# Attention values of tokens 512 to 1023: new PSUM placement and interleaving with the softmax units

A Trainium2 kernel in raw Bass, reviewed for correctness before it was run.

## The reference

~~~python
import numpy as np
import jax
import jax.numpy as jnp
def _softmax(x, axis=-1):
    return jax.nn.softmax(x, axis=axis)
def _gelu(x):
    return jax.nn.gelu(x, approximate=True)
def _silu(x):
    return jax.nn.silu(x)
def _sigmoid(x):
    return jax.nn.sigmoid(x)
def _layernorm(x, axis=-1, eps=1e-05):
    m = jnp.mean(x, axis=axis, keepdims=True)
    v = jnp.var(x, axis=axis, keepdims=True)
    return (x - m) / jnp.sqrt(v + eps)
def _scatter_add(tgt, idx, src, axis=0):
    return tgt.at[idx].add(src)
def _segment_sum(src, seg, n):
    return jax.ops.segment_sum(src, seg, n)
kernel_name = 'mk_conv_attn_hybrid_d2_conv_nchw384_r2_3d1904'
def setup_inputs(seed: int=0):
    np.random.seed(seed)
    _w = jnp.asarray
    def _rec_inputs():
        import jax
        import jax.numpy as jnp
        _gk = jax.random.key(seed)
        x = -0.0002221 + 1 * jax.random.normal(jax.random.fold_in(_gk, 1), (16, 192, 32, 32), jnp.float32)
        return x
    x = _rec_inputs()
    def _L0_conv_setup():
        import jax, jax.numpy as jnp
        import numpy as np
        B, C, S, NH = (16, 192, 32, 8)
        HC = C // NH
        EPS = 1e-05
        def _dwconv(x, w, b):
            y = jax.lax.conv_general_dilated(x, w, window_strides=(1, 1), padding='SAME', feature_group_count=x.shape[1], dimension_numbers=('NCHW', 'OIHW', 'NCHW'))
            return y + b[None, :, None, None]
        def _proj(xn, wp, bp, wd, bd):
            b_, c_, s1, s2 = xn.shape
            xh = xn.reshape(b_, NH, HC, s1, s2)
            y = jnp.einsum('bhcij,hoc->bhoij', xh, wp) + bp[None, :, :, None, None]
            y = _dwconv(y.reshape(b_, c_, s1, s2), wd, bd).reshape(b_, NH, HC, s1, s2)
            return jnp.transpose(y, (0, 1, 4, 3, 2)).reshape(b_, NH, s2 * s1, HC)
        key = jax.random.key(seed)
        ks = jax.random.split(key, 10)
        sc = 0.05
        n = lambda k, shape: jax.random.normal(k, shape, jnp.float32) * sc
        return {'x': jax.random.normal(ks[0], (B, C, S, S), jnp.float32), 'ln_g': jnp.ones((C, S, S), jnp.float32), 'ln_b': jnp.zeros((C, S, S), jnp.float32), 'wq_p': n(ks[1], (NH, HC, HC)), 'bq_p': jnp.zeros((NH, HC), jnp.float32), 'wq_d': n(ks[2], (C, 1, 3, 3)), 'bq_d': jnp.zeros((C,), jnp.float32), 'wk_p': n(ks[3], (NH, HC, HC)), 'bk_p': jnp.zeros((NH, HC), jnp.float32), 'wk_d': n(ks[4], (C, 1, 3, 3)), 'bk_d': jnp.zeros((C,), jnp.float32), 'wv_p': n(ks[5], (NH, HC, HC)), 'bv_p': jnp.zeros((NH, HC), jnp.float32), 'wv_d': n(ks[6], (C, 1, 3, 3)), 'bv_d': jnp.zeros((C,), jnp.float32), 'alpha': jnp.ones((NH,), jnp.float32), 'w_f': n(ks[7], (C, C)), 'b_f': jnp.zeros((C,), jnp.float32)}
    _L0_conv_all = _L0_conv_setup()
    _L0_conv_in = {k: v for k, v in _L0_conv_all.items() if k in ('ln_g', 'ln_b', 'wq_p', 'bq_p', 'wq_d', 'bq_d', 'wk_p', 'bk_p', 'wk_d', 'bk_d', 'wv_p', 'bv_p', 'wv_d', 'bv_d', 'alpha', 'w_f', 'b_f')}
    del _L0_conv_all
    def _L1_attn_setup():
        import jax, jax.numpy as jnp
        import numpy as np
        B, T, C = (64, 128, 192)
        H, HS = (6, 32)
        key = jax.random.key(seed)
        k1, k2, k3, k4 = jax.random.split(key, 4)
        scale_qkv = (1.0 / C) ** 0.5
        scale_proj = (1.0 / (H * HS)) ** 0.5
        return {'x': jax.random.normal(k1, (B, T, C), dtype=jnp.float32), 'W_qkv': jax.random.normal(k2, (3 * H * HS, C), dtype=jnp.float32) * scale_qkv, 'W_proj': jax.random.normal(k3, (C, H * HS), dtype=jnp.float32) * scale_proj, 'b_proj': jax.random.normal(k4, (C,), dtype=jnp.float32) * 0.01}
    _L1_attn_all = _L1_attn_setup()
    _L1_attn_in = {k: v for k, v in _L1_attn_all.items() if k in ('W_qkv', 'W_proj', 'b_proj')}
    del _L1_attn_all
    def _L1_ffn_setup():
        import jax, jax.numpy as jnp
        import numpy as np
        NUM_EXPERTS = 4
        TOP_K = 2
        DIM = 192
        HID = 4 * DIM
        key = jax.random.key(seed)
        ks = jax.random.split(key, 5)
        B, S = (16, 1024)
        scale_in = 1.0 / np.sqrt(DIM)
        scale_hid = 1.0 / np.sqrt(HID)
        return {'x': jax.random.normal(ks[0], (B, S, DIM), dtype=jnp.float32), 'gate_w': jax.random.normal(ks[1], (DIM, NUM_EXPERTS), dtype=jnp.float32) * scale_in, 'gate_b': jnp.zeros((NUM_EXPERTS,), dtype=jnp.float32), 'w1': jax.random.normal(ks[2], (NUM_EXPERTS, DIM, HID), dtype=jnp.float32) * scale_in, 'b1': jnp.zeros((NUM_EXPERTS, HID), dtype=jnp.float32), 'w2': jax.random.normal(ks[3], (NUM_EXPERTS, HID, DIM), dtype=jnp.float32) * scale_hid, 'b2': jnp.zeros((NUM_EXPERTS, DIM), dtype=jnp.float32)}
    _L1_ffn_all = _L1_ffn_setup()
    _L1_ffn_in = {k: v for k, v in _L1_ffn_all.items() if k in ('gate_w', 'gate_b', 'w1', 'b1', 'w2', 'b2')}
    del _L1_ffn_all
    return {'x': x, 'L0_conv_ln_g': _L0_conv_in['ln_g'], 'L0_conv_ln_b': _L0_conv_in['ln_b'], 'L0_conv_wq_p': _L0_conv_in['wq_p'], 'L0_conv_bq_p': _L0_conv_in['bq_p'], 'L0_conv_wq_d': _L0_conv_in['wq_d'], 'L0_conv_bq_d': _L0_conv_in['bq_d'], 'L0_conv_wk_p': _L0_conv_in['wk_p'], 'L0_conv_bk_p': _L0_conv_in['bk_p'], 'L0_conv_wk_d': _L0_conv_in['wk_d'], 'L0_conv_bk_d': _L0_conv_in['bk_d'], 'L0_conv_wv_p': _L0_conv_in['wv_p'], 'L0_conv_bv_p': _L0_conv_in['bv_p'], 'L0_conv_wv_d': _L0_conv_in['wv_d'], 'L0_conv_bv_d': _L0_conv_in['bv_d'], 'L0_conv_alpha': _L0_conv_in['alpha'], 'L0_conv_w_f': _L0_conv_in['w_f'], 'L0_conv_b_f': _L0_conv_in['b_f'], 'L1_attn_W_qkv': _L1_attn_in['W_qkv'], 'L1_attn_W_proj': _L1_attn_in['W_proj'], 'L1_attn_b_proj': _L1_attn_in['b_proj'], 'L1_ffn_gate_w': _L1_ffn_in['gate_w'], 'L1_ffn_gate_b': _L1_ffn_in['gate_b'], 'L1_ffn_w1': _L1_ffn_in['w1'], 'L1_ffn_b1': _L1_ffn_in['b1'], 'L1_ffn_w2': _L1_ffn_in['w2'], 'L1_ffn_b2': _L1_ffn_in['b2']}
def reference(x, L0_conv_ln_g, L0_conv_ln_b, L0_conv_wq_p, L0_conv_bq_p, L0_conv_wq_d, L0_conv_bq_d, L0_conv_wk_p, L0_conv_bk_p, L0_conv_wk_d, L0_conv_bk_d, L0_conv_wv_p, L0_conv_bv_p, L0_conv_wv_d, L0_conv_bv_d, L0_conv_alpha, L0_conv_w_f, L0_conv_b_f, L1_attn_W_qkv, L1_attn_W_proj, L1_attn_b_proj, L1_ffn_gate_w, L1_ffn_gate_b, L1_ffn_w1, L1_ffn_b1, L1_ffn_w2, L1_ffn_b2):
    import jax
    import jax.numpy as jnp
    def _L0_conv_ref(x, ln_g, ln_b, wq_p, bq_p, wq_d, bq_d, wk_p, bk_p, wk_d, bk_d, wv_p, bv_p, wv_d, bv_d, alpha, w_f, b_f):
        import jax, jax.numpy as jnp
        import numpy as np
        B, C, S, NH = (16, 192, 32, 8)
        HC = C // NH
        EPS = 1e-05
        def _dwconv(x, w, b):
            y = jax.lax.conv_general_dilated(x, w, window_strides=(1, 1), padding='SAME', feature_group_count=x.shape[1], dimension_numbers=('NCHW', 'OIHW', 'NCHW'))
            return y + b[None, :, None, None]
        def _proj(xn, wp, bp, wd, bd):
            b_, c_, s1, s2 = xn.shape
            xh = xn.reshape(b_, NH, HC, s1, s2)
            y = jnp.einsum('bhcij,hoc->bhoij', xh, wp) + bp[None, :, :, None, None]
            y = _dwconv(y.reshape(b_, c_, s1, s2), wd, bd).reshape(b_, NH, HC, s1, s2)
            return jnp.transpose(y, (0, 1, 4, 3, 2)).reshape(b_, NH, s2 * s1, HC)
        mu = jnp.mean(x, axis=(1, 2, 3), keepdims=True)
        var = jnp.mean((x - mu) ** 2, axis=(1, 2, 3), keepdims=True)
        xn = (x - mu) * jax.lax.rsqrt(var + EPS) * ln_g + ln_b
        Q = _proj(xn, wq_p, bq_p, wq_d, bq_d)
        K = _proj(xn, wk_p, bk_p, wk_d, bk_d)
        V = _proj(xn, wv_p, bv_p, wv_d, bv_d)
        logits = jnp.einsum('bhnc,bhnd->bhcd', K, Q) / alpha[None, :, None, None]
        attn = jax.nn.softmax(logits, axis=-1)
        out = jnp.einsum('bhnc,bhcd->bhnd', V, attn)
        b_, _, _, s = x.shape
        out = out.reshape(b_, NH, s, s, HC)
        out = jnp.transpose(out, (0, 1, 4, 3, 2)).reshape(b_, C, s, s)
        return jnp.einsum('bcij,oc->boij', out, w_f) + b_f[None, :, None, None] + xn
    def _L1_attn_ref(x, W_qkv, W_proj, b_proj):
        import jax, jax.numpy as jnp
        import numpy as np
        B, T, C = (64, 128, 192)
        H, HS = (6, 32)
        Bq, Tq, Cq = x.shape
        qkv = jnp.einsum('btc,fc->btf', x, W_qkv)
        qkv = qkv.reshape(Bq, Tq, H, 3, HS)
        k = qkv[..., 0, :]
        q = qkv[..., 1, :]
        v = qkv[..., 2, :]
        scale = HS ** (-0.5)
        wei = jnp.einsum('bqhd,bkhd->bhqk', q, k) * scale
        causal = jnp.tril(jnp.ones((Tq, Tq), dtype=bool))
        wei = jnp.where(causal[None, None], wei, -jnp.inf)
        wei = jax.nn.softmax(wei, axis=-1)
        out = jnp.einsum('bhqk,bkhd->bqhd', wei, v).reshape(Bq, Tq, H * HS)
        out = jnp.einsum('btf,cf->btc', out, W_proj) + b_proj
        out = jnp.einsum('btf,cf->btc', out, W_proj) + b_proj
        return out
    def _L1_ffn_ref(x, gate_w, gate_b, w1, b1, w2, b2):
        import jax, jax.numpy as jnp
        import numpy as np
        NUM_EXPERTS = 4
        TOP_K = 2
        DIM = 192
        HID = 4 * DIM
        scores = jnp.einsum('bsd,de->bse', x, gate_w) + gate_b
        probs = jax.nn.softmax(scores, axis=-1)
        topk_vals, topk_idx = jax.lax.top_k(probs, TOP_K)
        mask = jnp.sum(jax.nn.one_hot(topk_idx, NUM_EXPERTS, dtype=probs.dtype), axis=-2)
        masked = probs * mask
        masked = masked / (jnp.sum(masked, axis=-1, keepdims=True) + 1e-09)
        h = jax.nn.gelu(jnp.einsum('bsd,edh->ebsh', x, w1) + b1[:, None, None, :], approximate=False)
        y = jnp.einsum('ebsh,ehd->ebsd', h, w2) + b2[:, None, None, :]
        out = jnp.einsum('bse,ebsd->bsd', masked, y)
        return out
    def _gn(v, G=32, eps=1e-05):
        B_, C_, H_, W_ = v.shape
        g = v.reshape(B_, G, C_ // G, H_, W_)
        m = jnp.mean(g, axis=(2, 3, 4), keepdims=True)
        s = jnp.var(g, axis=(2, 3, 4), keepdims=True)
        return ((g - m) / jnp.sqrt(s + eps)).reshape(v.shape)
    def _ln_c(v, eps=1e-06):
        m = jnp.mean(v, axis=1, keepdims=True)
        s = jnp.var(v, axis=1, keepdims=True)
        return (v - m) / jnp.sqrt(s + eps)
    def _ln_t(v, eps=1e-05):
        m = jnp.mean(v, axis=-1, keepdims=True)
        s = jnp.var(v, axis=-1, keepdims=True)
        return (v - m) / jnp.sqrt(s + eps)
    def _to_tokens(v):
        B_, C_, H_, W_ = v.shape
        return v.reshape(B_, C_, H_ * W_).transpose(0, 2, 1)
    def _from_tokens(t, like):
        B_, C_, H_, W_ = like.shape
        return t.transpose(0, 2, 1).reshape(B_, C_, H_, W_)
    x = _L0_conv_ref(x, L0_conv_ln_g, L0_conv_ln_b, L0_conv_wq_p, L0_conv_bq_p, L0_conv_wq_d, L0_conv_bq_d, L0_conv_wk_p, L0_conv_bk_p, L0_conv_wk_d, L0_conv_bk_d, L0_conv_wv_p, L0_conv_bv_p, L0_conv_wv_d, L0_conv_bv_d, L0_conv_alpha, L0_conv_w_f, L0_conv_b_f)
    t = _to_tokens(x)
    t = t + _L1_attn_ref(_ln_t(t), L1_attn_W_qkv, L1_attn_W_proj, L1_attn_b_proj)
    t = t + _L1_ffn_ref(_ln_t(t), L1_ffn_gate_w, L1_ffn_gate_b, L1_ffn_w1, L1_ffn_b1, L1_ffn_w2, L1_ffn_b2)
    x = _from_tokens(t, x)
    return x
_drawn_inputs = setup_inputs
def setup_inputs(seed=0):
    import zlib
    import numpy as np
    out = dict(_drawn_inputs(seed))
    spreads = {'L0_conv_ln_g': (1.0, 0.2),
     'L0_conv_ln_b': (0.0, 0.1),
     'L0_conv_bq_p': (0.0, 0.1),
     'L0_conv_bq_d': (0.0, 0.1),
     'L0_conv_bk_p': (0.0, 0.1),
     'L0_conv_bk_d': (0.0, 0.1),
     'L0_conv_bv_p': (0.0, 0.1),
     'L0_conv_bv_d': (0.0, 0.1),
     'L0_conv_alpha': (1.0, 0.6),
     'L0_conv_b_f': (0.0, 0.1),
     'L1_ffn_gate_b': (0.0, 0.1),
     'L1_ffn_b1': (0.0, 0.1),
     'L1_ffn_b2': (0.0, 0.1)}
    factors = {'L0_conv_wq_p': 3.902, 'L0_conv_wk_p': 5.529}
    for name, (base, spread) in spreads.items():
        noise = np.random.default_rng([zlib.crc32(name.encode()), seed]).standard_normal(out[name].shape)
        drawn = base * np.exp(spread * noise) if base else spread * noise
        out[name] = jnp.asarray(drawn.astype(out[name].dtype))
    for name, factor in factors.items():
        out[name] = (out[name] * factor).astype(out[name].dtype)
    return out
~~~

## The kernel before

This version passed the check below.

Parts that the change does not touch are left out, as marked.

~~~python
from contextlib import ExitStack
import concourse.bass as bass
from concourse import mybir
F32 = mybir.dt.float32
F32R = mybir.dt.float32r
BF16 = mybir.dt.bfloat16
I32 = mybir.dt.int32
U32 = mybir.dt.uint32
ALU = mybir.AluOpType
ACT = mybir.ActivationFunctionType
AX = mybir.AxisListType.X
NEG = -3.0e38
P = 128
BANK = 512
def hybrid_block_kernel(nc, x, ln_g, ln_b, conv_w, conv_bias_row, conv_taps, conv_bias, alpha_rows, w_f_t, b_f,
                        w_qkv_a, w_qkv_b, w_proj, w_proj_t, b_proj, gate_w_a, gate_w_b, gate_b, w1_a, w1_b, b1_t,
                        w2, b2, out):
    B, C, SH, SW = x.shape
    N = SH * SW
    NC = N // P
    HALF = C // 2
    NH, HC = conv_w.shape[1], conv_w.shape[0]
    HPH = NH // 2
    CM = conv_w.shape[2]
    PW = SW + 2
    XP = 1160
    SL = SH * PW
    TAPS = [3 * dy + dx for dy in range(3) for dx in range(3)]
    SHIFT = [PW * dy + dx for dy in range(3) for dx in range(3)]
    STACKS = [TAPS[:5], TAPS[5:]]
    KROWS = [(HC + 1) * len(s) for s in STACKS]
    H, D = 6, C // 6
    PAIR_GROUPS = 3
    SCALE = float(D) ** -0.5
    E = gate_w_a.shape[1]
    HID = w1_a.shape[1] // E
    J = HID // P
    CB = C - P
    CE = C + E
    QC = N // BANK
    TPC = BANK // P
    PAIRS = NH // 2
    W = 32
    ROUNDS = [(kind, n) for f in range(2) for kind, n in (("pair", 2 * f), ("pair", 2 * f + 1), ("values", f))]
    NR = len(ROUNDS)
    assert (N, C, CB, QC, HC * NH) == (1024, 192, 64, 2, C) and KROWS[0] <= P
    NBLK = 2 * B * N // BANK + E - 1
    OPENED = 2 * N // BANK
    NT = NBLK * J
    W1L = HID
    WL = 4 * W1L + J * 2 * C
    BL = J + C
    scratch = nc.dram_tensor("padded_scratch", [C, XP], F32, kind="Internal").ap()
    inside_taps = nc.dram_tensor("inside_taps", [len(TAPS), SL], F32, kind="Internal").ap()
    routed = nc.dram_tensor("routed_rows", [NBLK * BANK, C], F32, kind="Internal").ap()
    answers = nc.dram_tensor("expert_rows", [NBLK * BANK, C], F32, kind="Internal").ap()
    zero_rows = nc.dram_tensor("zero_rows", [BANK, C], F32, kind="Internal").ap()
    tokens = nc.dram_tensor("token_rows", [B, P, NC, C], F32, kind="Internal").ap()
    with ExitStack() as ctx:
# ... lines 60 to 79 left out
        RING = 4 * 2 * SL
# ... lines 81 to 88 left out
        U = place[0]
        wconv = [sb(f"wconv{s}", [P, NH, 3 * W]) for s in range(2)]
        wb_all = at("wb_all", [P, E, BL], F32, U)
        TAB = U + size([P, E, BL], F32)
# ... lines 93 to 138 left out
        xn = at("xn", [HALF, 2, N], F32, place[0])
        v_sb = at("v_sb", [P, NC, C], F32, place[0])
        norm_sb = at("norm_sb", [P, 2 * P], F32, place[0] + 4 * NC * C)
        aT = at("aT", [P, 2 * P], F32, place[0] + 4 * NC * C + 4 * 2 * P)
# ... lines 143 to 145 left out
        TP = slice(HALF, HALF + 1)
# ... lines 147 to 155 left out
        R_T = place[0]
# ... lines 157 to 159 left out
        NP = 3
        p_sb = [at(f"p_sb{n}", [P, N], F32, R_T + 4096 * n) for n in range(NP)]
        R = place[0]
        K = 1024
        QS = at("QS", [P, 2, H, BANK], F32R, R)
# ... lines 165 to 180 left out
        KS = at("KS", [P, H, N], F32R, R + 24 * K)
# ... lines 182 to 185 left out
        PT = [at(f"PT{h}", [P, NC, P], F32, R + (48 + 4 * h) * K) for h in range(H)]
        A_END = R + 72 * K
# ... lines 188 to 216 left out
        ctx.enter_context(nc.sbuf_tensor("whole_map", [P, max(A_END, place[0]) // 4], F32))
        ps = ctx.enter_context(nc.psum_tensor("ps", [P, 8 * BANK], F32))
        def bank(b, n=1):
            return ps[:, b * BANK:(b + n) * BANK]
        def sem(name):
            return ctx.enter_context(nc.semaphore(name))
# ... lines 223 to 225 left out
        lnT_ps, qk_ps, v_ps, s_ps, pT_ps, pv_ps, norm_ps, o_ps, stat_ps, count_ps = sems(
            "lnT_ps qk_ps v_ps s_ps pT_ps pv_ps norm_ps o_ps stat_ps count_ps")
        conv_sb, e_sb, mix_sb, T_hi, qk_hi, v_done, exp_sb, PT_act, norm_cp, gexp_sb = sems(
            "conv_sb e_sb mix_sb T_hi qk_hi v_done exp_sb PT_act norm_cp gexp_sb")
        chain, qkT_sb, qkT_sb2, lm_sb, attn_sb, attnT_sb, y_sb, veps, xhat_sb, T_lo, qk_lo, mx_sb, PT_dve, linv_sb, at_sb, o_sb = sems(
            "chain qkT_sb qkT_sb2 lm_sb attn_sb attnT_sb y_sb veps xhat_sb T_lo qk_lo mx_sb PT_dve linv_sb at_sb o_sb")
# ... lines 232 to 237 left out
        WAVES = [(0, 2 * P), (2 * P, BANK), (BANK, N)]
# ... lines 239 to 245 left out
        RING_LOADS = 16 * len(TAPS)
        STACK_LOADS = 16 * 3
        SENT = 16 * 2 * NC
# ... lines 249 to 312 left out
        SOFT = [(qc, h) for qc in range(NC) for h in range(H)]
        NU = len(SOFT)
# ... lines 315 to 320 left out
            return ps[:, b * BANK:b * BANK + w]
        def last_user(n):
            users = [m for m in range(n) if set(score_banks(m)) & set(score_banks(n))]
            return users[-1] if users else None
        def newly_scored():
            ahead, with_unit, n = [0, 1, 2], [], 3
            for m in range(NU):
                mine = []
                while n < NU and n <= m + (2 if wide_unit(n) else 3):
                    mine.append(n)
                    n += 1
                with_unit.append(mine)
            return ahead, with_unit
        SCORED_FIRST, SCORED = newly_scored()
        STAT_UNITS = (14, 17)
        class Passage:
            def __init__(self, with_image):
                self.pieces, self.of, self.stat = [], [[] for _ in SOFT], {}
                taken = {"act": 0, "dve": 0}
                for n, (qc, h) in enumerate(SOFT):
                    for k0 in range(0, qc + 1, TPC):
                        eng = "dve" if k0 else "act"
                        taken[eng] += 1
                        self.of[n].append(len(self.pieces))
                        self.pieces.append((eng, taken[eng], k0, min(TPC, qc + 1 - k0)))
                    if with_image and n in STAT_UNITS:
                        self.stat[STAT_UNITS.index(n)] = len(self.pieces)
                        self.pieces.append(("stat", STAT_UNITS.index(n), 0, 0))
                self.taken = taken
            def done(self, n, eng):
                return max([self.pieces[t][1] for m in range(n + 1) for t in self.of[m] if self.pieces[t][0] == eng],
                           default=0)
        PASSAGES = [Passage(True), Passage(False)]
        N_ACT, N_DVE = PASSAGES[0].taken["act"], PASSAGES[0].taken["dve"]
        NPT = N_ACT + N_DVE
        def passage(i):
            return PASSAGES[0 if i + 1 < B else 1]
        def pass_bank(t):
            return 4 + t % 2
        def blocks_before(i, t):
            return NPT * i + sum(p[0] != "stat" for p in passage(i).pieces[:t + 1])
        def acc_of(qc):
            return bank(6 + qc % 2)
        def token_bank(k):
            return k % 6
        NORM_BANK = (6, 4)
        def value_bank(k):
            return (6, 7, 6, 7, 4, 5, 6, 7)[k]
        QK_ORDER = [(0, 0), (1, 0), (2, 0), (0, 1), (1, 1), (2, 1)]
        NQ = len(QK_ORDER)
        QK_FIRST = PAIR_GROUPS
        COUNT_BANK = 7
        COUNT_COL = 0
        UNITS = [(i, c) for i in range(B) for c in range(QC)]
        def finish_block(u):
            i, c = UNITS[u]
            return OPENED * (i + 1) + E - 1 + 2 + c
        UNIT_OF = {finish_block(u): u for u in range(len(UNITS))}
        def acc_bank(r, tt):
            return 2 + (TPC * r + tt) % 5
        def wait_down(eng, n):
            if n % J == J - 1:
                eng.wait_ge(acc_ps, 2 * (n // J + 1))
            else:
                eng.wait_ge(down_ps, (J - 1) * (n // J) + n % J + 1)
        LATE = 7
        LATE_USES = []
        for r in range(-1, NBLK):
            if r + 1 < NBLK:
                LATE_USES += [("x", r + 1, 0), ("x", r + 1, 1)]
            if r in UNIT_OF:
                LATE_USES += [("out", UNIT_OF[r], 0), ("out", UNIT_OF[r], 1)]
        LATE_USES += [("out", u, part) for u in range(len(UNITS)) if finish_block(u) >= NBLK for part in range(2)]
        @block.sync
        def _(sp):
            load_image(sp, 0)
            sp.dma_start(lng[:, :, :], ln_g.rearrange("(h p) a b -> p h (a b)", h=2)).then_inc(w_ld["ln"], 16)
            sp.dma_start(lnb[:, :, :], ln_b.rearrange("(h p) a b -> p h (a b)", h=2)).then_inc(w_ld["ln"], 16)
            sp.wait_ge(setup_pool, 3)
            for tap in TAPS:
                sp.dma_start(inside_taps[tap:tap + 1, :], inside[:, SHIFT[tap]:SHIFT[tap] + SL]
                             ).then_inc(dram_written, 16)
            sp.wait_ge(dram_written, 16 * len(TAPS))
            for p in range(PAIRS):
                for s, taps in enumerate(STACKS):
                    nt = len(taps)
                    sp.dma_start(ring[p][s][HC * nt:HC * nt + nt, :, :],
                                 inside_taps[taps[0]:taps[0] + nt, :].unsqueeze(1).to_broadcast([nt, 2, SL])
                                 ).then_inc(w_ld["mask"], 16)
            write_scratch(sp, 0, 0)
            load_pairs(sp, 0, 0)
            write_scratch(sp, 0, 1)
            sp.dma_start(gw_bc[:, 0:P, :], gate_w_a.partition_broadcast(P)).then_inc(w_ld["gate"], 16)
            sp.dma_start(gw_bc[:, P:C, :], gate_w_b[0:CB, :].partition_broadcast(P)).then_inc(w_ld["gate"], 16)
# ... lines 415 to 716 left out
        def _(dve):
# ... lines 718 to 988 left out
            BIG = 131072.0
# ... lines 990 to 1175 left out
            TERMS = [(kk, a) for a in range(2) for kk in range(TPC)]
# ... lines 1177 to 1186 left out
                    low_x(r + 1, j // 4)
                if j == J - 1 and r + 1 in UNIT_OF:
                    for kk, a in TERMS[0:2]:
                        combine(UNIT_OF[r + 1], kk, a)
                if j in (1, 2, 3) and r in UNIT_OF:
                    for kk, a in TERMS[2 * j:2 * j + 2]:
                        combine(UNIT_OF[r], kk, a)
            for pair in range(2):
                answer(NBLK - 1, pair)
            for u in range(len(UNITS)):
                if finish_block(u) >= NBLK:
                    for kk, a in TERMS:
                        combine(u, kk, a)
        @block.scalar
        def _(act):
            a = nc.scalar
            def conv_out(i, r):
                kind, n = ROUNDS[r]
                act.wait_ge(conv_ps, NR * i + r + 1)
                if kind == "pair" and n >= 2:
                    act.wait_ge(qkT_ps, 2 * (PAIRS * i + n - 1))
                if i == 0 and r == 0:
                    act.wait_ge(w_ld["small"], 16 * 14)
                col = n if kind == "pair" else PAIRS + n
                dst = qk_pair[n % 2][:, :] if kind == "pair" else vp[:, n, :]
                a.activation(dst, bank(2 * (r % 2), 2), ACT.Identity, bias=convb[:, col:col + 1]).then_inc(conv_sb, 1)
            def conv_qk(i, p):
                act.wait_ge(qkT_ps, 2 * (PAIRS * i + p) + 2)
                a.activation(qkt[:, TPC:NC, p, :], bank(5).rearrange("p (k c) -> p k c", c=P), ACT.Copy
                             ).then_inc(qkT_sb2, 1)
            def channel_exp(i, f):
                act.wait_ge(lm_sb, 2 * i + f + 1)
                a.activation(lm[:, f, :], lm[:, f, :], ACT.Exp, bias=sm[:, f:f + 1],
                             accum_out=sm[:, 2 + f:3 + f]).then_inc(e_sb, 1)
            def mixing(i, f):
                act.wait_ge(mix_ps, 2 * i + f + 1)
                a.activation(mix[:, f, :], bank(6 + f)[:, 2 * P:2 * P + CE], ACT.Copy).then_inc(mix_sb, 1)
            def gate_exp(i):
                act.wait_ge(gsub, i + 1)
                a.activation(gx[:, :, :], gs[:, :, :], ACT.Exp).then_inc(gexp_sb, 1)
            def high_channels(i, j):
                for n, dst in enumerate((T0, T1)):
                    act.wait_ge(lnT_ps, 4 * i + 2 * j + n + 1)
                    a.activation(dst[:, BANK * j:BANK * (j + 1)], bank(NORM_BANK[j] + n), ACT.Copy).then_inc(T_hi, 1)
            def values_out(i, k):
                act.wait_ge(v_ps, NC * i + k + 1)
                a.activation(v_sb[:, k, :], bank(value_bank(k))[:, 0:C], ACT.Copy).then_inc(v_done, 1)
            def exponentials(i, n):
                qc, h = SOFT[n]
                act.wait_ge(mx_sb, NU * i + n + 1)
                if i or n >= NP:
                    act.wait_ge(pT_ps, blocks_before(i, passage(i).of[n - NP][-1]) if n >= NP else NPT * i)
                a.activation(p_sb[n % NP][:, 0:P * (qc + 1)], score_place(n), ACT.Exp, bias=nmx[:, qc, h:h + 1],
                             accum_out=ls[:, qc, h:h + 1]).then_inc(exp_sb, 1)
            def blocks_out(i, n):
                qc, h = SOFT[n]
                for t in passage(i).of[n]:
                    eng, count, k0, nb = passage(i).pieces[t]
                    if eng == "act":
                        act.wait_ge(pT_ps, blocks_before(i, t))
                        if qc:
                            act.wait_ge(pv_ps, 2 * (NC * i + qc - 1) + (1 if h < 4 else 2))
                        if n in (0, 2 * H):
                            stacks_loaded(act, i, n // (2 * H))
                        a.activation(PT[h][:, k0:k0 + nb, :],
                                     bank(pass_bank(t))[:, 0:P * nb].rearrange("p (k q) -> p k q", q=P), ACT.Copy
                                     ).then_inc(PT_act, 1)
            def norms_out(i, qc):
                act.wait_ge(norm_ps, NC * i + qc + 1)
                if i or qc:
                    act.wait_ge(at_sb, NC * i + qc)
                a.activation(norm_sb[:, :], acc_of(qc)[:, 2 * P:4 * P], ACT.Copy).then_inc(norm_cp, 1)
            act.wait_ge(setup_pool, 1)
            for s, taps in enumerate(STACKS):
                nt = len(taps)
                for j, tap in enumerate(taps):
                    a.dma_start(wconv[s][HC * j:HC * (j + 1), :, 0:CM], conv_w).then_inc(w_ld["conv"], 16)
                    a.dma_start(wtap[s][HC * j:HC * (j + 1), :, :],
                                conv_taps[tap].partition_broadcast(HC)).then_inc(w_ld["conv"], 16)
                a.dma_start(wconv[s][HC * nt:HC * nt + nt, :, 0:CM],
                            conv_bias_row.partition_broadcast(nt)).then_inc(w_ld["conv"], 16)
                a.dma_start(wtap[s][HC * nt:HC * nt + nt, :, :],
                            conv_taps[taps[0]:taps[0] + nt]).then_inc(w_ld["conv"], 16)
            for j in range(2):
                a.dma_start(convb[W * j:W * j + HC, 0:PAIRS], conv_bias[0:HC, j:NH:2],
                            allow_slow_non_contiguous=True).then_inc(w_ld["small"], 16)
                a.dma_start(convb[W * (2 + j):W * (2 + j) + HC, 0:PAIRS], conv_bias[W:W + HC, j:NH:2],
                            allow_slow_non_contiguous=True).then_inc(w_ld["small"], 16)
            a.dma_start(wp_src[0][0:P, :], w_proj[0:P, :]).then_inc(w_ld["proj"], 16)
            a.dma_start(wp_src[1][0:CB, :], w_proj[P:C, :]).then_inc(w_ld["proj"], 16)
            a.dma_start(wp_src[2][0:P, :], w_proj_t[0:P, :]).then_inc(w_ld["proj"], 16)
            a.dma_start(wp_src[3][0:CB, :], w_proj_t[P:C, :]).then_inc(w_ld["proj"], 16)
            a.dma_start(bp_src[:, 0:1], b_proj[0:P].rearrange("(p a) -> p a", a=1)).then_inc(w_ld["proj"], 16)
            a.dma_start(bp_src[0:CB, 1:2], b_proj[P:C].rearrange("(p a) -> p a", a=1)).then_inc(w_ld["proj"], 16)
            a.dma_start(bpb[:, :], b_proj.partition_broadcast(P)).then_inc(w_ld["proj"], 16)
            for j in range(HPH):
                a.dma_start(convb[W * j:W * j + HC, PAIRS:NR], conv_bias[2 * W:2 * W + HC, j:NH:HPH],
                            allow_slow_non_contiguous=True).then_inc(w_ld["small"], 16)
                a.dma_start(ralpha[W * j:W * j + HC, :], alpha_rows[HC * j:HC * (j + 1), :]
                            ).then_inc(w_ld["small"], 16)
            for j in range(2):
                a.dma_start(wf_t[W * j:W * j + HC, :, 0:C],
                            w_f_t.rearrange("(q j d) o -> j d q o", q=PAIRS, j=2)[j]).then_inc(w_ld["small"], 16)
            for r in range(2):
                conv_out(0, r)
            for i in range(B):
                conv_qk(i, 0)
                if i:
                    gate_exp(i - 1)
                conv_out(i, 2)
                conv_qk(i, 1)
                conv_out(i, 3)
                channel_exp(i, 0)
                conv_out(i, 4)
                conv_qk(i, 2)
                mixing(i, 0)
                conv_out(i, 5)
                conv_qk(i, 3)
                channel_exp(i, 1)
                mixing(i, 1)
                high_channels(i, 0)
                for n in range(NQ):
                    if n == QK_FIRST:
                        for k in range(2):
                            values_out(i, k)
                        high_channels(i, 1)
                        for k in range(2, TPC):
                            values_out(i, k)
                    f, nh = QK_ORDER[n]
                    if i == 0 and n == 0:
                        act.wait_ge(w_ld["zero"], 16)
                    act.wait_ge(qk_ps, NQ * i + n + 1)
                    a.activation(QKh[:, f, BANK * nh:BANK * (nh + 1)], bank(n % 4), ACT.Copy).then_inc(qk_hi, 1)
                for k in range(TPC, NC):
                    values_out(i, k)
                for n, (qc, h) in enumerate(SOFT):
                    exponentials(i, n)
                    if n:
                        blocks_out(i, n - 1)
                    if qc and h == 2:
                        norms_out(i, qc - 1)
                blocks_out(i, NU - 1)
                if i + 1 < B:
                    for r in range(2):
                        conv_out(i + 1, r)
                norms_out(i, NC - 1)
            gate_exp(B - 1)
            def high_x(r, half):
                act.wait_ge(xT_ps, 2 * r + half + 1)
                if r >= 2:
                    act.wait_ge(up_ps, J * (r - 1))
                a.activation((X0, X1)[half][r % 2][:, :], bank(LATE), ACT.Copy).then_inc(xT_hi, 1)
            def outputs(u, part):
                act.wait_ge(outT_ps, 2 * u + part + 1)
                if u >= 2 and part == 0:
                    act.wait_ge(out_st[u % 2], 32 * (u // 2))
                dst, rows = ((outs_a, P), (outs_b, CB))[part]
                a.activation(dst[u % 2][:, :], bank(LATE)[0:rows, :], ACT.Copy).then_inc(outs_sb, 1)
            for half in range(2):
                high_x(0, half)
            for n in range(NT):
                r, j = n // J, n % J
                act.wait_ge(up_ps, n + 1)
                if j == 0:
                    act.wait_ge(bcur_sb, r + 1)
                if n >= 2:
                    wait_down(act, n - 2)
                    act.wait_ge(lo_sb, n - 1)
                b1 = bcur[r % 2][:, j:j + 1]
                a.activation(g32[:, n % 2, :], bank(n % 2), ACT.Gelu, bias=b1)
                a.activation(g_hi[:, n % 2, :], bank(n % 2), ACT.Gelu, bias=b1).then_inc(gelu_sb, 1)
                if j in (2, 4) and r + 1 < NBLK:
                    high_x(r + 1, j // 4)
                if j == 5 and r in UNIT_OF:
                    outputs(UNIT_OF[r], 0)
                if j == 0 and r - 1 in UNIT_OF:
                    outputs(UNIT_OF[r - 1], 1)
            if NBLK - 1 in UNIT_OF:
                outputs(UNIT_OF[NBLK - 1], 1)
            for u in range(len(UNITS)):
                if finish_block(u) >= NBLK:
                    for part in range(2):
                        outputs(u, part)
        @block.tensor
        def _(pe):
            t = nc.tensor
# ... lines 1373 to 1447 left out
                         start=True, stop=False, skip_group_check=True)
                t.matmul(o[:, C:CE], xn[:, 0, P * k:P * (k + 1)], gcol[:, :], start=False, stop=False,
                         skip_group_check=True)
                t.matmul(o[:, HALF:CE], xn[:, 1, P * k:P * (k + 1)], ident_g[:, :], start=False, stop=False,
                         skip_group_check=True)
                t.matmul(o[:, 0:CE], vp[:, 0, P * k:P * (k + 1)], mix[:, 0, :], start=False, stop=False,
                         skip_group_check=True)
            def last_heads(i, k):
                t.matmul(bank(token_bank(k))[:, 0:CE], vp[:, 1, P * k:P * (k + 1)], mix[:, 1, :], start=False, stop=True,
                         skip_group_check=True).then_inc(y_ps, 1)
            def norm_transposes(i, j):
                pe.wait_ge(xhat_sb, NC * i + TPC * (j + 1))
                for b, c0 in ((NORM_BANK[j], 0), (NORM_BANK[j] + 1, P)):
                    if c0:
                        pe.wait_ge(xtwice_sb, 2 * i + j + 1)
                    for kk in range(TPC):
                        last = t.transpose(bank(b)[:, P * kk:P * (kk + 1)],
                                           xhat[j][:, kk, c0:c0 + P], ident[:, :])
                    last.then_inc(lnT_ps, 1)
            qkv = ((T0, wqa_hi), (T0, wqa_lo), (T2, wqa_hi), (T1, wqb_hi), (T1, wqb_lo))
            def queries_keys(i, nh):
                group = range(QK_FIRST * nh, QK_FIRST * (nh + 1))
                def term(n, m):
                    f = QK_ORDER[n][0]
                    act_part, w_part = qkv[m]
                    return t.matmul(bank(n % 4), w_part[:, P * f:P * (f + 1)],
                                    act_part[:, BANK * nh:BANK * (nh + 1)], start=m == 0, stop=m == 4)
                pe.wait_ge(T_hi, 4 * i + 2 * nh + 1)
                for n in group:
                    if n >= 4:
                        pe.wait_ge(qk_lo, NQ * i + n - 3)
                    else:
                        pe.wait_ge(y_sb, NC * i + min(NC - 1 + n, NC))
                    term(n, 0)
                    term(n, 1)
                pe.wait_ge(T_lo, 4 * i + 2 * nh + 1)
                for n in group:
                    term(n, 2)
                pe.wait_ge(T_hi, 4 * i + 2 * nh + 2)
                pe.wait_ge(T_lo, 4 * i + 2 * nh + 2)
                for n in group:
                    term(n, 3)
                    term(n, 4).then_inc(qk_ps, 1)
            def values_of_tokens(i, k):
                if k in (2, 3):
                    pe.wait_ge(v_done, NC * i + k - 1)
                if k in (6, 7):
                    pe.wait_ge(v_done, NC * i + k - 3)
                for m, (act_part, w_part) in enumerate(qkv):
                    last = t.matmul(bank(value_bank(k))[:, 0:C], act_part[:, P * k:P * (k + 1)],
                                    w_part[:, 2 * C:3 * C], start=m == 0, stop=m == 4)
                last.then_inc(v_ps, 1)
            def passed(i, t):
                if t < 2:
                    pe.wait_ge(v_done, NC * (i + 1))
                    return
                eng, count, _, _ = passage(i).pieces[t - 2]
                if eng == "act":
                    pe.wait_ge(PT_act, N_ACT * i + count)
                elif eng == "dve":
                    pe.wait_ge(PT_dve, N_DVE * i + count)
                elif count == 0:
                    pe.wait_ge(xstat, 2 * (i + 1) + 2)
                else:
                    pe.wait_ge(img_veps, i + 2)
            def query_scores(i, n):
                qc, h = SOFT[n]
                if n == 0:
                    pe.wait_ge(qk_lo, NQ * (i + 1))
                if qc in (0, 2, TPC) and h < 2:
                    pe.wait_ge(key_ld[qc // 2][h], STACK_LOADS * (i + 1))
                    pe.wait_ge(query_ld[qc // 2][h], STACK_LOADS * (i + 1))
                if last_user(n) is not None:
                    pe.wait_ge(exp_sb, NU * i + last_user(n) + 1)
                o = score_place(n)
                for k0 in range(0, P * (qc + 1), BANK):
                    keys = min(BANK, P * (qc + 1) - k0)
                    t.matmul(o[:, k0:k0 + keys], QS[0:96, qc // TPC, h, P * (qc % TPC):P * (qc % TPC + 1)], KS[0:96, h, k0:k0 + keys],
                             start=True, stop=k0 + keys < P * (qc + 1), skip_group_check=True)
                t.matmul(o[:, P * qc:P * (qc + 1)], ident_bf[:, :], keep_q[:, :], start=False, stop=True,
                         skip_group_check=True).then_inc(s_ps, 1)
            def blocks(i, n):
                pe.wait_ge(exp_sb, NU * i + n + 1)
                for piece in passage(i).of[n]:
                    _, _, k0, nb = passage(i).pieces[piece]
                    passed(i, piece)
                    for k in range(nb):
                        last = t.transpose(bank(pass_bank(piece))[:, P * k:P * (k + 1)],
                                           p_sb[n % NP][:, P * (k0 + k):P * (k0 + k + 1)], ident[:, :])
                    last.then_inc(pT_ps, 1)
            def image_stat(i, n):
                piece = passage(i).stat[n]
                passed(i, piece)
                (average_mean, average_var)[n](pe, i + 1, pass_bank(piece))
            def blocks_taken(i, n):
                pe.wait_ge(PT_act, N_ACT * i + passage(i).done(n, "act"))
                pe.wait_ge(PT_dve, N_DVE * i + passage(i).done(n, "dve"))
            def four_heads(i, qc):
                blocks_taken(i, H * qc + 3)
                if qc == 0:
                    pe.wait_ge(v_done, NC * (i + 1))
                if qc >= 2:
                    pe.wait_ge(o_sb, NC * i + qc - 1)
                for kb in range(qc + 1):
                    for h in range(4):
                        last = t.matmul(acc_of(qc)[D * h:D * (h + 1), 0:P], v_sb[:, kb, D * h:D * (h + 1)],
                                        PT[h][:, kb, :], start=kb == 0, stop=kb == qc, skip_group_check=True)
                last.then_inc(pv_ps, 1)
            def two_heads(i, qc):
                blocks_taken(i, H * qc + 5)
                for kb in range(qc + 1):
                    for j in range(2):
                        row, h = 2 * D * (kb % 2) + D * j, 4 + j
                        last = t.matmul(acc_of(qc)[row:row + D, P:2 * P], v_sb[:, kb, D * h:D * (h + 1)],
                                        PT[h][:, kb, :], start=kb < 2, stop=kb + 2 > qc, skip_group_check=True)
                last.then_inc(pv_ps, 1)
            def norms(i, qc):
                pe.wait_ge(wide_sb, NC * i + qc + 1)
                for half in range(2):
                    last = t.transpose(acc_of(qc)[:, P * (2 + half):P * (3 + half)],
                                       linv_wide[:, 4 * half:4 * (half + 1), :].rearrange("p h d -> p (h d)"),
                                       ident[:, :])
                last.then_inc(norm_ps, 1)
            def output_projection(i, qc):
                pe.wait_ge(at_sb, NC * i + qc + 1)
                rows = P if qc else 2 * D
                o = acc_of(qc)[:, 0:CE]
                t.matmul(o, aT[:, 0:P], w2pa[:, :], start=True, stop=False, skip_group_check=True)
                t.matmul(o, aT[0:rows, P:2 * P], w2pb[0:rows, :], start=False, stop=True, skip_group_check=True
                         ).then_inc(o_ps, 1)
            def counts(i):
                pe.wait_ge(rowsum_sb, i + 1)
                pe.wait_ge(o_sb, NC * (i + 1))
                o = bank(COUNT_BANK)[:, COUNT_COL:COUNT_COL + 2 * E]
                t.matmul(o[:, 0:E], earlier[:, :], rowsum[:, :], start=True, stop=True, skip_group_check=True)
                t.matmul(o[:, E:2 * E], ones128[:, :], rowsum[:, :], start=True, stop=True, skip_group_check=True
                         ).then_inc(count_ps, 1)
            for r in range(2):
                conv(0, r)
            conv_transposes(0, 0)
            for i in range(B):
                conv(i, 2)
                conv_transposes(i, 1)
                conv(i, 3)
                channel_products(i, 0)
                if i:
                    counts(i - 1)
                conv(i, 4)
                conv_transposes(i, 2)
                attention_transpose(i, 0)
                conv(i, 5)
                mixing(i, 0)
                conv_transposes(i, 3)
                pe.wait_ge(mix_sb, 2 * i + 1)
                pe.wait_ge(xn_flat, 2 * (i + 1))
                pe.wait_ge(conv_sb, NR * i + 5)
                input_and_first_heads(i, 0)
                channel_products(i, 1)
                input_and_first_heads(i, 1)
                pe.wait_ge(conv_sb, NR * i + 6)
                input_and_first_heads(i, 2)
                attention_transpose(i, 1)
                input_and_first_heads(i, 3)
                mixing(i, 1)
                input_and_first_heads(i, 4)
                pe.wait_ge(mix_sb, 2 * i + 2)
                for k in range(4):
                    last_heads(i, k)
                input_and_first_heads(i, 5)
                for k in range(4, 6):
                    last_heads(i, k)
                for k in (6, 7):
                    pe.wait_ge(y_sb, NC * i + k - 5)
                    input_and_first_heads(i, k)
                    last_heads(i, k)
                norm_transposes(i, 0)
                queries_keys(i, 0)
                for k in range(2):
                    values_of_tokens(i, k)
                norm_transposes(i, 1)
                for k in range(2, TPC):
                    values_of_tokens(i, k)
                queries_keys(i, 1)
                for k in range(TPC, NC):
                    values_of_tokens(i, k)
                if not i:
                    pe.wait_ge(setup_pool, 8)
                for n in SCORED_FIRST:
                    query_scores(i, n)
                for n, (qc, h) in enumerate(SOFT):
                    for m in SCORED[n]:
                        query_scores(i, m)
                    if n == NU - 1 and i + 1 < B:
                        conv(i + 1, 0)
                    blocks(i, n)
                    if i + 1 < B and n in STAT_UNITS:
                        image_stat(i, STAT_UNITS.index(n))
                    if h == 5:
                        four_heads(i, qc)
                    if qc and h == 1:
                        two_heads(i, qc - 1)
                        norms(i, qc - 1)
                    if qc and h == 3:
                        output_projection(i, qc - 1)
                if i + 1 < B:
                    conv(i + 1, 1)
                two_heads(i, NC - 1)
                norms(i, NC - 1)
                if i + 1 < B:
                    conv_transposes(i + 1, 0)
                output_projection(i, NC - 1)
            counts(B - 1)
            pe.wait_ge(o_sb, NC * B)
            pe.wait_ge(count_sb, B)
            pe.wait_ge(w_split, 1)
            pe.wait_ge(table_sb, 1)
            def late_free(use):
                n = LATE_USES.index(use)
                if not n:
                    return
                kind, idx, part = LATE_USES[n - 1]
                if kind == "x":
                    pe.wait_ge(xT_lo, 2 * idx + part + 1)
                    pe.wait_ge(xT_hi, 2 * idx + part + 1)
                else:
                    pe.wait_ge(outs_sb, 2 * idx + part + 1)
            def x_transposes(r, half):
                late_free(("x", r, half))
                if half == 0:
                    pe.wait_ge(xgt_ld[r % 3], 32 * (r // 3 + 1))
                for tt in range(TPC):
                    last = t.transpose(bank(LATE)[:, P * tt:P * (tt + 1)], xgt[r % 3][:, tt, P * half:P * (half + 1)],
                                       ident[:, :])
                last.then_inc(xT_ps, 1)
            def out_transposes(u, part):
                late_free(("out", u, part))
                pe.wait_ge(comb, 2 * TPC * (u + 1))
                c0, rows = ((0, P), (P, CB))[part]
                for kk in range(TPC):
# ... lines 1687 to 1689 left out
            def up(n):
# ... lines 1691 to 1698 left out
                x0, x1, x2 = X0[r % 2], X1[r % 2], X2[r % 2]
                for m, (act_part, part) in enumerate(((x0, 0), (x0, 1), (x2, 0), (x1, 2), (x1, 3))):
                    last = t.matmul(bank(n % 2), w[:, W1L * part + P * j:W1L * part + P * (j + 1)], act_part[:, :],
                                    start=m == 0, stop=m == 4)
                last.then_inc(up_ps, 1)
# ... lines 1704 to 1749 left out
def kernel(**inputs):
# ... lines 1751 to 1787 left out
    aps = [nc.dram_tensor(k, v.shape, mybir.dt.from_np(v.dtype), kind="ExternalInput").ap() for k, v in arrays.items()]
    out = nc.dram_tensor("out", a["x"].shape, F32, kind="ExternalOutput").ap()
# ... lines 1790 to 1793 left out
~~~

## The change

The values of the last four token chunks are no longer computed in one block between the query/key projections and the scores. Each is issued with one of the first four softmax units, so TensorE and ScalarE fill gaps there and the first exponentials start sooner. The four results share bank 7 in two 256-column halves. That leaves banks 4 and 5 to the probability transposes and bank 6 to the first accumulator, and the `v_done` waits are rewritten to match.

~~~diff
--- before.py
+++ after.py
@@ -363,10 +363,12 @@
             return bank(6 + qc % 2)
         def token_bank(k):
             return k % 6
         NORM_BANK = (6, 4)
-        def value_bank(k):
-            return (6, 7, 6, 7, 4, 5, 6, 7)[k]
+        def value_place(k):
+            if k < TPC:
+                return bank(6 + k % 2)[:, 0:C]
+            return bank(7)[:, 2 * P * (k % 2):2 * P * (k % 2) + C]
         QK_ORDER = [(0, 0), (1, 0), (2, 0), (0, 1), (1, 1), (2, 1)]
         NQ = len(QK_ORDER)
         QK_FIRST = PAIR_GROUPS
         COUNT_BANK = 7
@@ -1229,9 +1231,9 @@
                     act.wait_ge(lnT_ps, 4 * i + 2 * j + n + 1)
                     a.activation(dst[:, BANK * j:BANK * (j + 1)], bank(NORM_BANK[j] + n), ACT.Copy).then_inc(T_hi, 1)
             def values_out(i, k):
                 act.wait_ge(v_ps, NC * i + k + 1)
-                a.activation(v_sb[:, k, :], bank(value_bank(k))[:, 0:C], ACT.Copy).then_inc(v_done, 1)
+                a.activation(v_sb[:, k, :], value_place(k), ACT.Copy).then_inc(v_done, 1)
             def exponentials(i, n):
                 qc, h = SOFT[n]
                 act.wait_ge(mx_sb, NU * i + n + 1)
                 if i or n >= NP:
@@ -1316,14 +1318,14 @@
                     if i == 0 and n == 0:
                         act.wait_ge(w_ld["zero"], 16)
                     act.wait_ge(qk_ps, NQ * i + n + 1)
                     a.activation(QKh[:, f, BANK * nh:BANK * (nh + 1)], bank(n % 4), ACT.Copy).then_inc(qk_hi, 1)
-                for k in range(TPC, NC):
-                    values_out(i, k)
                 for n, (qc, h) in enumerate(SOFT):
                     exponentials(i, n)
                     if n:
                         blocks_out(i, n - 1)
+                    if TPC + n < NC:
+                        values_out(i, TPC + n)
                     if qc and h == 2:
                         norms_out(i, qc - 1)
                 blocks_out(i, NU - 1)
                 if i + 1 < B:
@@ -1490,17 +1492,18 @@
                     term(n, 4).then_inc(qk_ps, 1)
             def values_of_tokens(i, k):
                 if k in (2, 3):
                     pe.wait_ge(v_done, NC * i + k - 1)
+                if k in (4, 5):
+                    pe.wait_ge(v_done, NC * i + TPC)
                 if k in (6, 7):
-                    pe.wait_ge(v_done, NC * i + k - 3)
+                    pe.wait_ge(v_done, NC * i + k - 1)
                 for m, (act_part, w_part) in enumerate(qkv):
-                    last = t.matmul(bank(value_bank(k))[:, 0:C], act_part[:, P * k:P * (k + 1)],
+                    last = t.matmul(value_place(k), act_part[:, P * k:P * (k + 1)],
                                     w_part[:, 2 * C:3 * C], start=m == 0, stop=m == 4)
                 last.then_inc(v_ps, 1)
             def passed(i, t):
                 if t < 2:
-                    pe.wait_ge(v_done, NC * (i + 1))
                     return
                 eng, count, _, _ = passage(i).pieces[t - 2]
                 if eng == "act":
                     pe.wait_ge(PT_act, N_ACT * i + count)
@@ -1543,10 +1546,10 @@
                 pe.wait_ge(PT_act, N_ACT * i + passage(i).done(n, "act"))
                 pe.wait_ge(PT_dve, N_DVE * i + passage(i).done(n, "dve"))
             def four_heads(i, qc):
                 blocks_taken(i, H * qc + 3)
-                if qc == 0:
-                    pe.wait_ge(v_done, NC * (i + 1))
+                if qc < 2:
+                    pe.wait_ge(v_done, NC * i + TPC * (qc + 1))
                 if qc >= 2:
                     pe.wait_ge(o_sb, NC * i + qc - 1)
                 for kb in range(qc + 1):
                     for h in range(4):
@@ -1627,17 +1630,17 @@
                 norm_transposes(i, 1)
                 for k in range(2, TPC):
                     values_of_tokens(i, k)
                 queries_keys(i, 1)
-                for k in range(TPC, NC):
-                    values_of_tokens(i, k)
                 if not i:
                     pe.wait_ge(setup_pool, 8)
                 for n in SCORED_FIRST:
                     query_scores(i, n)
                 for n, (qc, h) in enumerate(SOFT):
                     for m in SCORED[n]:
                         query_scores(i, m)
+                    if TPC + n < NC:
+                        values_of_tokens(i, TPC + n)
                     if n == NU - 1 and i + 1 < B:
                         conv(i + 1, 0)
                     blocks(i, n)
                     if i + 1 < B and n in STAT_UNITS:
~~~

## The check

The check is the build for the chip, then a run in the instruction-level simulator with its race detector on. The run must end, and the outputs must be finite and agree with the reference within bounds. The ways it can end:

A. it passes
B. a data race: two accesses to the same memory (SBUF, PSUM or DRAM) that nothing orders, a PSUM bank conflict among them
C. a semaphore race: a wait that different increments can meet, or an increment or clear that is not ordered with a wait and can change what the wait sees
D. deadlock or hang: instructions wait on each other for ever, whether the build finds the cycle, the simulator stops, or the run times out
E. NaN or inf turns up in an output or on the way
F. wrong values: finite, but they differ from the reference by more than the check allows
G. a read of memory that was never written or still holds another tile's data, or an access out of bounds
H. the build refuses the kernel: no space, an operand or instruction that the hardware rules do not allow, or a check of the builder such as low-precision accumulation
I. the chip stops the program with an error

## The review, before the run

**Counts and progress.** `v_ps` and `v_done` still rise by 8 per image, in order of k, each from one engine.
- On TensorE, unit n issues its scores, then values 4+n, then `blocks(i, n)`.
- On ScalarE, unit n issues exp n, then `blocks_out(n-1)`, then `values_out(4+n)`.
- Values 4 and 5 need `v_done` 8i+4, which the copies before the loop supply.
- Values 6 need 8i+5, from the copy in ScalarE's unit 0. Values 7 need 8i+6, from unit 1.
- `values_out(4+n)` waits for a matmul group issued before `blocks(i, n)`. No cycle is visible.

**Banks 4 and 5.** `passed` no longer waits for `t < 2`. The last users there are the second norm transposes. `queries_keys(i, 1)` already waits for `T_hi` and `T_lo` at 4i+4, so both readers are finished. Safe.

**Bank 6.** `four_heads(i, 0)` waits for 8i+4, which covers the copy of values 2, the last in bank 6. It reads only `v_sb[:, 0]`. Safe.

**Bank 7 against the accumulator.** `four_heads(i, 1)` waits for 8i+8 before it writes bank 7. Later chunks of `v_sb` are covered by the same wait. Safe.

**Operands read later.** `p_sb` starts at `R_T` in 4096-byte steps and probably overlays T0 to T2.
- Units 0 to 3 write only columns 0:128 of `p_sb`, while values 4 to 7 read columns 512:1024 of T.
- Values 0 to 3 read the low half, and ScalarE has waited for them before exp 0.
- The first exponential reaching column 512 is unit 24, long after `values_out(7)`.

This is safe on the assumption of 4-byte T tiles; the layout lines are not shown.

**Shapes and accumulation.** The second half covers columns 256:448, inside 512. Each value group is closed before the next `start=True`, so clearing the bank's written-bits loses no partial sum. The arithmetic is unchanged.

**Bank 7 among the values themselves.** This deserves the least trust. Chunks 4, 5, 6 and 7 all go to `bank(7)[:, 2 * P * (k % 2):...]`. The waits protect a half, not the bank.

`if k in (4, 5): pe.wait_ge(v_done, NC * i + TPC)` lets values 5 start once the first four chunks are copied. It does not require chunk 4 to have left bank 7. Other paths that could order the two:
- Between values 4 and 5, TensorE runs `blocks(i, 0)`, which needs `exp_sb` NU*i+1.
- It then runs the score unit in `SCORED[1]`, unit 4. If narrow scores rotate over four banks, that unit also needs only exp 0.
- ScalarE signals exp 0 before it issues `values_out(i, 4)`.

So nothing orders TensorE's write of columns 256:448 against ScalarE's read of columns 0:192. Both use all 128 partitions of one bank.

The pattern repeats:
- Values 6 wait for 8i+5, while `values_out(5)` may still be reading. That copy also follows `blocks_out(0)`, so it is late.
- Values 7 wait for 8i+6, while `values_out(6)` may still be reading.

The Trainium skill's page "PSUM — Partial Sum Buffer" says that two engines on the same bank and quadrant at once collide even at disjoint columns, and that the guard must be per bank rather than per address. The old placement (6, 7, 6, 7, 4, 5, 6, 7) respected this: reuse of bank 6 or 7 waited for that bank's previous reader. The visible code elsewhere also hands over whole banks. Even the image statistics take a turn in the pass-bank rotation.

A bank-wide guard would need `v_done` at 8i+k for each k from 5 to 7. The new waits fall short by one copy each time. If the detector compared only byte ranges, the halves would look disjoint and the version would pass.

Chances: A 0.20, B 0.69, C 0.01, D 0.03, E 0.01, F 0.02, G 0.02, H 0.01, I 0.01.

Forecast: B

## The result

The version failed with a data race.

~~~text
PsumBankConflict: PSUM bank conflict (core 0): Activation READ(ps) and the earlier PE WRITE(ps) both use PSUM bank 7, partitions 0-31, and nothing orders them: the earlier instruction is PE instruction #303 and engine Activation is only synchronized with PE instructions through #295. Two engines may not access one 2048-byte PSUM bank within the same 32-partition quadrant at the same time, reads included and whether or not their bytes overlap (here partitions 0-127 on PE and 0-127 on Activation): the bank is one single-ported RAM per partition and the hardware does not arbitrate. On trn2 the NEFF runs to completion and NRT reports TRAINIUM_NC_ERROR_TYPE_PSUM_COLLISION (NRT_EXEC_COMPLETED_WITH_ERR, code 1004), a colliding read can return corrupted data and a colliding Activation or DVE write is mostly dropped; measured for every pairing of a PE write, an Activation read or write and a DVE read or write in one block, clean across quadrants and across banks. Order the two with a semaphore wait, or put them on different banks. (neuron-cc's scheduler fences such pairs, in a pass concourse does not run; Tile serializes the accesses to each PSUM bank.)
Prior Instruction I-27950 :  PE Matmult out=[dt.float32@ps_set+3840:[[4096, 128], [1, 192]]] in=[dt.float32r@wqkv_b_lo_74_set+384:[[576, 128], [1, 192]], dt.float32r@T1_128_set+640:[[1024, 128], [1, 128]]] start_tensor_calc=False stop_tensor_calc=True tile_size=(128, 128) tile_position=(0, 0)  update:S[v_ps]++1
Current Instruction I-18898 : ACT Activation wait:S[v_ps]>=5 out=[dt.float32@v_sb_118_set+768:[[1536, 128], [1, 192]]] in=[dt.float32@ps_set+3584:[[4096, 128], [1, 192]], 0, 1, 0] func=ActivationFunctionType.Copy  update:S[v_done]++1
~~~

## The repair

A later version passed the same check. Against the failing version:

~~~diff
--- before.py
+++ after.py
@@ -358,22 +358,20 @@
         def pass_bank(t):
             return 4 + t % 2
         def blocks_before(i, t):
             return NPT * i + sum(p[0] != "stat" for p in passage(i).pieces[:t + 1])
         def acc_of(qc):
             return bank(6 + qc % 2)
         def token_bank(k):
             return k % 6
         NORM_BANK = (6, 4)
-        def value_place(k):
-            if k < TPC:
-                return bank(6 + k % 2)[:, 0:C]
-            return bank(7)[:, 2 * P * (k % 2):2 * P * (k % 2) + C]
+        def value_bank(k):
+            return 6 + k % 2
         QK_ORDER = [(0, 0), (1, 0), (2, 0), (0, 1), (1, 1), (2, 1)]
         NQ = len(QK_ORDER)
         QK_FIRST = PAIR_GROUPS
         COUNT_BANK = 7
         COUNT_COL = 0
         UNITS = [(i, c) for i in range(B) for c in range(QC)]
         def finish_block(u):
             i, c = UNITS[u]
             return OPENED * (i + 1) + E - 1 + 2 + c
@@ -1226,19 +1224,19 @@
             def gate_exp(i):
                 act.wait_ge(gsub, i + 1)
                 a.activation(gx[:, :, :], gs[:, :, :], ACT.Exp).then_inc(gexp_sb, 1)
             def high_channels(i, j):
                 for n, dst in enumerate((T0, T1)):
                     act.wait_ge(lnT_ps, 4 * i + 2 * j + n + 1)
                     a.activation(dst[:, BANK * j:BANK * (j + 1)], bank(NORM_BANK[j] + n), ACT.Copy).then_inc(T_hi, 1)
             def values_out(i, k):
                 act.wait_ge(v_ps, NC * i + k + 1)
-                a.activation(v_sb[:, k, :], value_place(k), ACT.Copy).then_inc(v_done, 1)
+                a.activation(v_sb[:, k, :], bank(value_bank(k))[:, 0:C], ACT.Copy).then_inc(v_done, 1)
             def exponentials(i, n):
                 qc, h = SOFT[n]
                 act.wait_ge(mx_sb, NU * i + n + 1)
                 if i or n >= NP:
                     act.wait_ge(pT_ps, blocks_before(i, passage(i).of[n - NP][-1]) if n >= NP else NPT * i)
                 a.activation(p_sb[n % NP][:, 0:P * (qc + 1)], score_place(n), ACT.Exp, bias=nmx[:, qc, h:h + 1],
                              accum_out=ls[:, qc, h:h + 1]).then_inc(exp_sb, 1)
             def blocks_out(i, n):
                 qc, h = SOFT[n]
@@ -1485,26 +1483,22 @@
                 pe.wait_ge(T_lo, 4 * i + 2 * nh + 1)
                 for n in group:
                     term(n, 2)
                 pe.wait_ge(T_hi, 4 * i + 2 * nh + 2)
                 pe.wait_ge(T_lo, 4 * i + 2 * nh + 2)
                 for n in group:
                     term(n, 3)
                     term(n, 4).then_inc(qk_ps, 1)
             def values_of_tokens(i, k):
-                if k in (2, 3):
-                    pe.wait_ge(v_done, NC * i + k - 1)
-                if k in (4, 5):
-                    pe.wait_ge(v_done, NC * i + TPC)
-                if k in (6, 7):
+                if k >= 2:
                     pe.wait_ge(v_done, NC * i + k - 1)
                 for m, (act_part, w_part) in enumerate(qkv):
-                    last = t.matmul(value_place(k), act_part[:, P * k:P * (k + 1)],
+                    last = t.matmul(bank(value_bank(k))[:, 0:C], act_part[:, P * k:P * (k + 1)],
                                     w_part[:, 2 * C:3 * C], start=m == 0, stop=m == 4)
                 last.then_inc(v_ps, 1)
             def passed(i, t):
                 if t < 2:
                     return
                 eng, count, _, _ = passage(i).pieces[t - 2]
                 if eng == "act":
                     pe.wait_ge(PT_act, N_ACT * i + count)
                 elif eng == "dve":
@@ -1541,20 +1535,20 @@
             def image_stat(i, n):
                 piece = passage(i).stat[n]
                 passed(i, piece)
                 (average_mean, average_var)[n](pe, i + 1, pass_bank(piece))
             def blocks_taken(i, n):
                 pe.wait_ge(PT_act, N_ACT * i + passage(i).done(n, "act"))
                 pe.wait_ge(PT_dve, N_DVE * i + passage(i).done(n, "dve"))
             def four_heads(i, qc):
                 blocks_taken(i, H * qc + 3)
-                if qc < 2:
-                    pe.wait_ge(v_done, NC * i + TPC * (qc + 1))
+                if qc == 0:
+                    pe.wait_ge(v_done, NC * (i + 1))
                 if qc >= 2:
                     pe.wait_ge(o_sb, NC * i + qc - 1)
                 for kb in range(qc + 1):
                     for h in range(4):
                         last = t.matmul(acc_of(qc)[D * h:D * (h + 1), 0:P], v_sb[:, kb, D * h:D * (h + 1)],
                                         PT[h][:, kb, :], start=kb == 0, stop=kb == qc, skip_group_check=True)
                 last.then_inc(pv_ps, 1)
             def two_heads(i, qc):
                 blocks_taken(i, H * qc + 5)
~~~

## Which parts matter

Each of these was run through the same check:

- only the part of the repair at lines 1550 to 1551 (from `if qc < 2:`) of the failing version: failed with a data race, as before
- the repair without its part at lines 1550 to 1551 (from `if qc < 2:`) of the failing version: passed the check

## Why

**What collided.** The message names both sides, and the offsets identify them.

- The reading instruction is ScalarE's copy of chunk 4 in image 0. It waits for `S[v_ps]>=5`, and `NC * i + k + 1` is 5 for i = 0, k = 4. It writes `v_sb_118_set+768`, which is 4 × 192. It reads `ps_set+3584`, which is 7 × 512: column 0 of bank 7.
- The earlier instruction is TensorE's last matmul of chunk 5. Its `T1` offset is 640 = 128 × 5, and it closes the group and increments `v_ps`. It writes `ps_set+3840`, which is 3584 + 256: column 256 of bank 7.

**Why nothing orders them.** The failing placement puts chunks 4 to 7 in halves of one bank:

`return bank(7)[:, 2 * P * (k % 2):2 * P * (k % 2) + C]`

The wait in front of chunk 5 is:

`if k in (4, 5): pe.wait_ge(v_done, NC * i + TPC)`

For image 0 this is `v_done` ≥ 4, which the copies of chunks 0 to 3 already meet. The copy of chunk 4 is the one that raises `v_done` to 5.

Between chunks 4 and 5, TensorE runs `blocks(i, 0)`, which needs exponential 0, and score unit 4. On ScalarE, exponential 0 precedes `values_out(i, 4)`, so that wait does not cover the copy. From the other side, the copy waits only for chunk 4's matmuls.

The printed numbers fit. After chunk 4's last matmul come one transpose, two matmuls of score unit 4 and five matmuls of chunk 5. That is eight instructions, and 295 + 8 = 303.

The same shortfall stands later in the code. Chunk 6 waits for 8i+5 while the copy of chunk 5 would make it 8i+6. Chunk 7 waits for 8i+6 while the copy of chunk 6 would make it 8i+7. The message shown reports one conflict, and these two do not appear in it.

**What the repair does.** `value_bank` returns `6 + k % 2`, so neighbouring chunks lie in different banks and chunk k reuses the bank of chunk k−2. The new wait, `if k >= 2: pe.wait_ge(v_done, NC * i + k - 1)`, means that chunks 0 to k−2 have been copied. Each reuse of a bank therefore waits for that bank's previous reader. The unordered pair itself is removed, so this is a cure and not a silencing.

The thresholds for chunks 5, 6 and 7 are unchanged at 8i+4, 8i+5 and 8i+6. Only chunk 4's falls, from 8i+4 to 8i+3. By this count the placement is the part that cures; the placement alone with the old waits was not run.

**What is not needed.** The change in `four_heads` has nothing to do with the failure. Alone it still failed with a data race, and the repair without it passed.

The code shows why it can be left out even though chunks 4 and 6 now use bank 6, where `four_heads(i, 0)` accumulates. `blocks_taken(i, 3)` waits for the fourth `PT_act` increment of the image. ScalarE issues that in its unit 4, after `values_out(i, 7)` in unit 3.

**An alternative, not run.** Keeping the halves and making chunks 5 to 7 wait for `NC * i + k` would also order each pair. It would give up the overlap of one chunk's matmuls with the previous chunk's copy.

**Not settled.** No run shows whether the two accesses actually overlapped in time, or whether any value came out wrong.

## On a chip

Yes, whenever the two accesses overlap in time. The Trainium skill's page "PSUM — Partial Sum Buffer" reports that a TensorE write and a ScalarE read in one bank and quadrant raise a collision error even at disjoint columns, that the run ends with status 1004, and that the colliding read mostly returns wrong data. Whether this kernel's timing makes them overlap on a chip was not run.

## The review in hindsight

The review named the failing pair and the right letter. The deciding step was to treat the bank, not the half, as the unit to be guarded: "The waits protect a half, not the bank."

It then closed the indirect routes. It followed TensorE through `blocks(i, 0)` and score unit 4. It set that against ScalarE's order, in which "ScalarE signals exp 0 before it issues `values_out(i, 4)`". That left only the `v_done` wait, one copy short, and the tool reported exactly this pair.

Its condition that narrow scores rotate over four banks rested on lines left out above. The result bears out that score unit 4 supplied no order.

Its suggested thresholds of 8i+k for chunks 5 to 7 would order the pairs in one bank. The passing version changed the placement instead, so those thresholds stay not run. No real flaw shows.

## What to carry to other kernels

When a change packs several PSUM results into one bank to free others, recount every wait per bank and quadrant, because disjoint columns do not separate a TensorE write from a ScalarE read. For each write, find the last access by each other engine to any part of that bank, reads and writes alike, and check that the write waits for something that orders it after that access, such as that access's own increment or that of a later compute instruction on the same engine. Two banks used in turn let a result be written while its predecessor is copied out, with a wait for the copy two results back.
